# A change to a kernel

A Trainium2 kernel in raw Bass. Each change is traced through the code before it is run; then its result is given, and at the end why.

## The inputs

From the reference program:

~~~python
kernel_name = 'mk_sandwich_d2_jaxref_r8_67a172'
~~~

The reference program's inputs, by name, type and shape:

~~~text
L0_attn_x: float32 [16, 256, 128]
L0_attn_wq: float32 [128, 128]
L0_attn_wkv: float32 [256, 128]
L0_attn_wo: float32 [128, 128]
L0_attn_gamma: float32 [128]
L0_attn_beta: float32 [128]
L0_ffn_in_proj_w: float32 [384, 128]
L0_ffn_in_proj_b: float32 [384]
L0_ffn_out_w: float32 [128, 128]
L0_ffn_out_b: float32 [128]
L0_ffn_ln1_g: float32 [128]
L0_ffn_ln1_b: float32 [128]
L0_ffn_router_w: float32 [8, 128]
L0_ffn_router_b: float32 [8]
L0_ffn_w1: float32 [8, 128, 128]
L0_ffn_b1: float32 [8, 128]
L0_ffn_w2: float32 [8, 128, 128]
L0_ffn_b2: float32 [8, 128]
L0_ffn_ln2_g: float32 [128]
L0_ffn_ln2_b: float32 [128]
L1_attn_ln_g: float32 [128]
L1_attn_ln_b: float32 [128]
L1_attn_W_in: float32 [128, 256]
L1_attn_conv_w: float32 [128, 1, 4]
L1_attn_conv_b: float32 [128]
L1_attn_dt_w: float32 [128, 128]
L1_attn_dt_b: float32 [128]
L1_attn_B_w: float32 [128, 16]
L1_attn_C_w: float32 [128, 16]
L1_attn_log_A: float32 [128]
L1_attn_D_param: float32 [128]
L1_attn_W_out: float32 [128, 128]
L1_ffn_w1_w: float32 [512, 128]
L1_ffn_w1_s: float32 [512]
L1_ffn_w2_w: float32 [512, 128]
L1_ffn_w2_s: float32 [512]
L1_ffn_h1_w: float32 [512, 512]
L1_ffn_h1_s: float32 [512]
L1_ffn_h2_w: float32 [512, 512]
L1_ffn_h2_s: float32 [512]
L1_ffn_w3_w: float32 [128, 512]
L1_ffn_w3_s: float32 [128]
~~~

## The kernel

This version passes the check below. Parts that the changes do not touch are left out, as marked.

~~~python
from contextlib import ExitStack
import concourse.bass as bass
from concourse import mybir
F32 = mybir.dt.float32
BF16 = mybir.dt.bfloat16
F32R = mybir.dt.float32r
U32 = mybir.dt.uint32
ALU = mybir.AluOpType
ACT = mybir.ActivationFunctionType
AX = mybir.AxisListType
P = 128
D = 128
NB, NT = 16, 256
# ... lines 14 to 23 left out
HID = 4
# ... lines 25 to 30 left out
for _name, _n in (("bq", 1), ("bk", 1), ("bv", 1), ("b1", NE), ("ln_g", 1), ("ln_b", 1), ("conv_w", 4), ("conv_b", 1),
                  ("dt_b", 1), ("log_A", 1), ("D_param", 1), ("w1_s", HID), ("w2_s", HID), ("h1_s", HID), ("h2_s", HID)):
# ... lines 33 to 66 left out
class LayerNorm:
# ... lines 68 to 76 left out
    def stats(self, dve, chain, src, l):
        for b in range(self.k):
            last = dve.bn_stats(self.st[l][:, b, :], src(b))
        chain.link(last)
        for b in range(self.k):
            last = dve.bn_aggr(self.mv[l][:, b, :], self.st[l][:, b, :])
        last.then_inc(self.mv_ready, 1)
# ... lines 84 to 105 left out
def build(nc, a, out):
    with ExitStack() as ctx:
# ... lines 108 to 111 left out
        ps = ctx.enter_context(nc.psum_tensor("ps", [P, 8, 512], F32))
# ... lines 113 to 133 left out
        w_m1 = sb("w_m1", [P, HID * D])
        w_m2 = sb("w_m2", [P, HID * D])
        w_h1 = sb("w_h1", [P, HID, HID * D])
        w_h2 = sb("w_h2", [P, HID, HID * D])
# ... lines 138 to 141 left out
        hid = sb("hid", [P, HID, 4 * P])
        ctx.close()
        ctx = outer
        h0_h, h0_l = (sb(n, [P, HID, 4 * P], F32R) for n in ("h0_h", "h0_l"))
        w_m3 = sb("w_m3", [P, HID, D])
        w3_s = sb("w3_s", [P, HID, D])
# ... lines 148 to 215 left out
        a_ln1, a_ln2, a_ln3, b_ln0, b_ln1, b_ln2, b_ln3 = (
            LayerNorm(n, 2, sb, lambda m: outer.enter_context(nc.semaphore(m)))
# ... lines 218 to 220 left out
        wm_h, wm_l = (sb(n, [P, 2, HID * D], F32R) for n in ("wm_h", "wm_l"))
        wh_h, wh_l = (sb(n, [P, 2, HID, HID * D], F32R) for n in ("wh_h", "wh_l"))
        new = lambda m: outer.enter_context(nc.semaphore(m))
        c_ve, c_rs = ([sb(f"{n}{k}", [P, 2, 2]) for k in range(4)] for n in ("c_ve", "c_rs"))
        c_ln1, c_ln2 = (LayerNorm(n, 2, sb, new, 4) for n in ("c_ln1", "c_ln2"))
# ... lines 226 to 243 left out
        c_r = [sb(f"c_r{k}", [P, 2, D]) for k in range(4)]
        h1_h, h1_l = (sb(n, [P, HID, 4 * P], F32R) for n in ("h1_h", "h1_l"))
# ... lines 246 to 254 left out
        hid_behind = sb("hid_behind", [P, HID, 4 * P])
        ctx.close()
        ctx = outer
        last_weights = [(wm_h[:, 0, :], wm_l[:, 0, :], w_m1[:, :]), (wm_h[:, 1, :], wm_l[:, 1, :], w_m2[:, :])]
        for w, whole in ((0, w_h1), (1, w_h2)):
            last_weights += [(wh_h[:, w, m, :], wh_l[:, w, m, :], whole[:, m, :]) for m in range(HID)]
        loads = {
            "a": [(ident[:, :], "c_ident"), (headmask[:, :], "c_headmask"), (vmask[:, :], "c_vmask"),
                  (pp[:, :], "pp"), (wa[:, :, :], "wa")],
            "b": [(rows[:, :, :], "rows"), (stage_f[2][:, :], "c_same"), (stage_f[3][:, :, :], "c_negsel"), (wf[:, :, :], "wf"), (w_router[:, :], "w_router"), (w_e1[:, :, :], "w_e1"), (w_e2[:, :, :], "w_e2"),
                  (b_e2[:, :], "b_e2"), (router_b[:, :, :], "router_b"), (iota[:, :], "c_iota")],
            "c": [(w_in[:, :], "w_in"), (w_dt[:, :], "w_dt"), (w_b[:, :], "w_b"), (w_c[:, :], "w_c"),
                  (w_conv[:, :, :], "conv_r"), (w_bR[:, :, :], "w_bR"), (w_cR[:, :, :], "w_cR"), (w_out[:, :], "w_out"),
                  (bmask[:, :, :, :], "c_bmask"), (cmask[:, :], "c_cmask"), (first[:, :], "c_first")],
            "d": [(w_m1[:, :], "w_m1"), (w_m2[:, :], "w_m2"), (w_h1[:, :, :], "w_h1"), (w_h2[:, :, :], "w_h2"),
                  (w_m3[:, :, :], "w_m3"), (w3_s[:, :, :], "w3_s")],
        }
        W_ALL = {k: 16 * len(v) for k, v in loads.items()}
        W_ALL["a"] += 16 * 2
        SEMS = """a_xn a_xb a_t_ps a_xh a_xl b_xh b_xl a_qk_ps a_v_ps a_qT a_hbd a_vbd a_s_ps a_tau a_m_ps a_msgT a_y_ps
            a_y a_zn a_z a_o a_x a_stored b_xn b_xb b_t_ps b_qk_ps b_v_ps b_kT b_hbd b_vT b_vbd b_s_ps b_sm b_ex
            b_pT b_m_ps b_ctx b_ctxt_ps b_msgT b_y b_y_ps b_zn b_h b_ht_ps b_hT b_hTl b_l_ps b_lg b_le b_hot b_hott_ps b_hotT b_on b_z b_o
            b_x c_xn_ c_t_ps c_xT_ c_in_ps c_zs_ c_xs_ c_dt_ps c_b_ps c_c_ps c_zb_ c_sp_
            c_dt_ c_dec c_bcT c_prod c_g1_ps c_term c_ys c_xd c_cbd c_wall c_wt_ps c_u c_yi1 c_bbd c_xr c_br_ps c_wendT c_st_ps
            c_hs c_hct_ps c_hcT c_yi_ps c_y c_out_ps c_o_ c_x d_xn_ d_t_ps d_xh d_xl d_y_ps d_yr d_o_ d_x d_stored""".split()
        S = {n: sem(n) for n in SEMS}
        he_ps, he_ready, e_done = (sem(n) for n in ("he_ps", "he_ready", "e_done"))
        IN, DT, BR, STATE, PAIRS, BC = 0, 1, 2, 3, 4, 5
        NDB = 2 * NB // 4
        LAST = NDB - 1
        b_sum_read, split_done = sem("b_sum_read"), sem("split_done")
        LATE, HE, ACC = 4, 5, 7
        def msg_ps(b):
            return ps[:, b, 0:2 * G * (BLK + 4)].rearrange("p (k g c) -> p k g c", k=2, c=BLK + 4)
        m_gu_ps, m_gate, m_raw, m_high, m_h0, m_h1_ps, m_h1_high, m_h1, m_h2_ps, m_h2, m_split, m_low = (
            sem(n) for n in ("m_gu_ps", "m_gate", "m_raw", "m_high", "m_h0", "m_h1_ps", "m_h1_high", "m_h1", "m_h2_ps",
                             "m_h2", "m_split", "m_low"))
        def up_bank(b, m):
            if (b, m) in TAIL_UP:
                return TAIL_UP[b, m]
            return 6
        def hidden_bank(b, w, m):
# ... lines 297 to 308 stand in the diff
            return HE if n < -1 else 0
        def nth(b, m):
            return HID * b + m + 1
        x1 = nc.dram_tensor("x1", (NB, NT, D), F32, kind="Internal").ap()
        by_seq = lambda t: t.rearrange("b (h p) d -> (b h) p d", p=P)
        by_step = lambda t: t.rearrange("b (k s) d -> k s b d", s=8)
        def xblk(t, i, c):
            return t[:, bass.ds(i + c, 1), :].rearrange("p o d -> p (o d)")
        def heads(g):
            return slice(BLK * g, BLK * g + BLK)
        def pair_bank(t):
            return BR if t == 0 else BC
        def bank(l, b, lo=0, hi=512):
            return ps[:, 4 * l + b, lo:hi]
        block = ctx.enter_context(nc.Block())
        @block.sync
        def _(sp):
            def load(per, first, issue):
                for l in LANES:
                    issue(0, l)
                with sp.Fori(1, ITER) as i:
                    for l in LANES:
                        sp.wait_ge(x_loaded[l], i * (16 * per) + first)
                        issue(i, l)
            def weights(part):
                for dst, name in loads[part]:
                    sp.dma_start(dst, a[name]).then_inc(w_loaded[part], 16)
            def load_step(src):
                def issue(i, l):
                    for b in range(2):
                        sp.dma_start(xblk(xB, i * 4, 2 * l + b),
                                     by_step(src)[bass.ds(i * 4 + 2 * l + b, 1)].rearrange("o s b d -> (o s) b d")
                                     ).then_inc(x_loaded[l], 16)
                return issue
            for t in range(NB):
                if t >= 2:
                    sp.wait_ge(x_loaded[t % 2], 16 * (t // 2))
                sp.dma_start(x[:, 2 * t:2 * t + 2, :], by_seq(a["x"])[2 * t:2 * t + 2].rearrange("b p d -> p b d")
# ... lines 347 to 362 left out
        def _(pool):
# ... lines 364 to 476 left out
            def stored(t):
                pool.wait_ge(S["c_o_"], t + 1)
                xt = xB[:, 2 * t:2 * t + 2, :]
                pool.tensor_tensor(xt, xt, c_r[t % 4][:, :, :], ALU.add).then_inc(S["c_x"], 1)
# ... lines 481 to 487 left out
                pool.tensor_tensor(xt, xt, d_y[:, :, :], ALU.add).then_inc(S["d_x"], 1)
            def step_c(n, have):
                chain.clear()
                entering, leaving = block_of(n, 4), block_of(n, 7)
                if n == 0:
                    products(1)
                if have(-2):
                    c_ln2.rstd_and_shift(pool, chain, eps, half, minus, (n - 2) % 4, n - 1)
                if entering is not None:
                    input_scale(entering)
# ... lines 498 to 514 left out
            def tail():
                chain.clear()
                output_scale(LAST - 2)
                c_ln2.rstd_and_shift(pool, chain, eps, half, minus, (NB - 1) % 4, NB)
                stored(NB - 1)
                input_scale(LAST)
                for b in (LAST - 2, LAST - 1, LAST):
                    if b > LAST - 2:
# ... lines 523 to 543 left out
        def _(act):
# ... lines 545 to 713 left out
            def output_norm(t):
                m = t % 4
                c_ln2.apply_act(act, lambda b: c_r[m][:, b, :], lambda b: c_r[m][:, b, :], m, t + 1
                                ).then_inc(S["c_o_"], 1)
            def states_out(t):
                act.wait_ge(S["c_hct_ps"], t + 1)
                act.activation(flat3(hcT[t % 2][:, :, :]), ps[:, STATE, :], ACT.Copy).then_inc(S["c_hcT"], 1)
# ... lines 721 to 735 left out
                if place == 1 and n == NB - 1:
                    decays(0)
            def weight_heads(n):
                if n == 0:
                    act.wait_ge(w_loaded["d"], W_ALL["d"])
                    act.wait_ge(S["b_x"], NB)
                for hi, lo, w in last_weights[2 * n:2 * n + 2]:
                    act.activation(hi, w, ACT.Copy).then_inc(m_split, 1)
            def turned_tokens(b):
                act.wait_ge(S["d_t_ps"], b + 1)
                if b == 0:
                    act.wait_ge(m_low, 2)
                act.activation(d_xh[:, :], ps[:, turned_bank(b), :], ACT.Copy).then_inc(S["d_xh"], 1)
            def gated(b, m):
                act.wait_ge(m_gu_ps, nth(b, m))
                act.activation(gate[m % 2][:, :], ps[:, up_bank(b, m), :], ACT.Silu, scale=vec("w1_s", m)).then_inc(m_gate, 1)
            def high0(b, m):
                if b == 0 and m == 0:
                    act.wait_ge(m_low, 2 + HID)
                act.wait_ge(m_raw, nth(b, m))
                act.activation(h0_h[:, m, :], raw[m % 2][:, :], ACT.Copy).then_inc(m_high, 1)
            def hidden1(b, m):
                act.wait_ge(m_h1_ps, nth(b, m))
                if m >= 2:
                    act.wait_ge(m_h1, nth(b, m - 2))
                chain.link(act.activation(raw[m % 2][:, :], ps[:, hidden_bank(b, 0, m), :], ACT.Gelu, scale=vec("h1_s", m)))
                act.activation(h1_h[:, m, :], raw[m % 2][:, :], ACT.Copy).then_inc(m_h1_high, 1)
            def hidden2(b, m):
                act.wait_ge(m_h2_ps, nth(b, m))
                dst = hid_behind if b >= LAST - 1 else hid
                act.activation(dst[:, m, :], ps[:, hidden_bank(b, 1, m), :], ACT.Gelu, scale=vec("h2_s", m)).then_inc(m_h2, 1)
            def step_c(n, have):
                chain.clear()
                entering, middle, ending = block_of(n, 4), block_of(n, 5), block_of(n, 6)
                if n == 0:
                    in_and_out(1)
                if have(1):
                    parts_of_step(n + 1)
                if have(2):
# ... lines 775 to 797 stand in the diff
                if entering is not None:
                    turned_tokens(entering)
# ... lines 800 to 820 stand in the diff
                    hidden1(middle, 3)
                if have(2):
                    in_and_out(n + 2)
                if n < 5:
                    weight_heads(n)
# ... lines 826 to 837 stand in the diff
                hidden1(b, 0)
                hidden1(b, 1)
                turned_tokens(c)
                hidden1(b, 2)
                hidden1(b, 3)
                gated(c, 0)
                gated(c, 1)
                high0(c, 0)
                high0(c, 1)
                for m in range(HID):
                    hidden2(b, m)
                gated(c, 2)
                gated(c, 3)
                high0(c, 2)
                high0(c, 3)
                for m in range(HID):
                    hidden1(c, m)
                for m in range(HID):
                    hidden2(c, m)
            for n in range(-6, NB + 1):
                step_b(n, n % 4, within(n))
                fill(n, 1)
            for n in range(0, NB + 1):
                step_c(n, within(n))
            tail()
        @block.vector
        def _(dve):
            chain = Chain(dve, dve_chain)
            dve.wait_ge(w_loaded["a"], W_ALL["a"])
            dve.tensor_copy(band[:, :], stage_f[1][:, :]).then_inc(cast_ready, 1)
            def split(dst_h, dst_l, src, done, before):
                dve.tensor_copy(dst_h, src).then_inc(done, 1)
                dve.wait_ge(done, before + 1)
                dve.tensor_tensor(dst_l, src, dst_h.bitcast(F32), ALU.subtract).then_inc(done, 1)
            def low_part(l, b, n, high, done):
                dve.wait_ge(high, n)
                dve.tensor_tensor(xl[l][:, :], ps[:, b, 0:NT], xh[l][:, :].bitcast(F32), ALU.subtract).then_inc(done, 1)
            def values(l, b, done):
# ... lines 876 to 886 left out
            def step_a(n, l, have):
                chain.clear()
                o = 1 - l
                if have(-1):
# ... lines 891 to 895 left out
                    a_ln2.stats(dve, chain, lambda b: t_y[o][:, b, :], o)
# ... lines 897 to 905 left out
                if have(3):
                    dve.wait_ge(x_loaded[o], 16 * ((n + 3) // 2 + 1))
                    a_ln1.stats(dve, chain, lambda b: x[:, 2 * n + 6 + b, :], o)
# ... lines 909 to 913 left out
                if have(-1):
                    dve.wait_ge(S["a_z"], n)
                    a_ln3.stats(dve, chain, lambda b: t_z[o][:, b, :], o)
# ... lines 917 to 929 left out
            def late_filling(n, q, have):
# ... lines 931 to 934 left out
                b_ln1.stats(dve, chain, lambda b: t_y[l][:, b, :], l)
# ... lines 936 to 973 left out
                b_ln0.stats(dve, chain, lambda b: xblk(xB, n * 2, 12 + b), l)
# ... lines 975 to 987 left out
            def step_b(n, q, have):
# ... lines 989 to 995 left out
                if have(2):
# ... lines 997 to 1000 left out
                    b_ln1.stats(dve, chain, lambda b: t_y[l][:, b, :], l)
# ... lines 1002 to 1040 left out
                if have(-1):
                    dve.wait_ge(S["b_z"], n)
                    b_ln3.stats(dve, chain, lambda b: t_z[o][:, b, :], o)
                if have(6):
# ... lines 1045 to 1048 left out
                    b_ln0.stats(dve, chain, lambda b: xblk(xB, n * 2, 12 + b), l)
# ... lines 1050 to 1082 left out
                if have(0):
                    b_ln2.stats(dve, chain, lambda b: t_yo[l][:, b, :], l)
# ... lines 1085 to 1111 left out
            def terms(t, k):
                l = t % 2
                if k == 0:
                    dve.wait_ge(S["c_wall"], t + 1)
                    if t + 1 < NB:
                        dve.wait_ge(S["c_bcT"], t + 2)
                dve.wait_ge(S["c_g1_ps"], 2 * t + k + 1)
                w = wall[l][:, :, :, :].rearrange("p c s t -> p s c t")
                split = lambda v: v.rearrange("p s (g c) t -> p s g c t", g=4)[:, :, 2 * k:2 * k + 2]
                dve.tensor_tensor(split(term[l][:, 0:HALF * PAIR].rearrange("p (s c t) -> p s c t", s=HALF, t=CH)),
                                  split(w[:, HALF:CH]),
                                  ps[:, PAIRS:PAIRS + 2, 0:WIDE].rearrange("p g (s c t) -> p s g c t", s=HALF, t=CH), ALU.mult)
                dve.tensor_tensor(split(term[l][:, HALF * PAIR:].rearrange("p (s c t) -> p s c t", s=HALF, t=HALF)),
                                  split(w[:, 0:HALF, :, HALF:CH]),
                                  ps[:, PAIRS:PAIRS + 2, WIDE:BC_AT].rearrange("p g (s c t) -> p s g c t", s=HALF, t=HALF),
                                  ALU.mult).then_inc(S["c_term"], 1)
            def add_sums(t):
                l = t % 2
                dve.wait_ge(S["c_ys"], t + 1)
                dve.wait_ge(S["c_yi1"], t + 1)
                chain.link(dve.tensor_tensor(yi[l][:, :], yi[l][:, :], term[l][:, (HALF - 1) * PAIR:HALF * PAIR], ALU.add))
            def gated(t):
                l = t % 2
                dve.wait_ge(S["c_zs_"], t + 1)
                by_chunk = lambda v: v.rearrange("p (k s t) -> p k s t", k=2, t=CH)
                dve.tensor_tensor(ya[l][:, :].rearrange("p (k t s) -> p k s t", k=2, t=CH), by_chunk(yi[l][:, :]),
                                  by_chunk(zs[t % 4][:, :]), ALU.mult).then_inc(S["c_y"], 1)
# ... lines 1139 to 1146 left out
            def summed_steps(t):
                l = t % 2
                dve.tensor_tensor_scan(cdt[l][:, :], first[:, :], dt[l][:, :], 0.0, ALU.mult, ALU.add
                                       ).then_inc(S["c_dt_"], 1)
            def statistics(t):
                dve.wait_ge(S["b_x"], t + 1)
                c_ln1.stats(dve, chain, lambda b: xblk(xB, 2 * t, b), t % 4)
            def weighted_input(t):
                l = t % 2
                dve.tensor_tensor(wall[l][:, :, CH - 1, :], dt[l][:, :].rearrange("p (c t) -> p c t", t=CH),
                                  xs[l][:, :].rearrange("p (c t) -> p c t", t=CH), ALU.mult).then_inc(S["c_u"], 1)
# ... lines 1158 to 1165 left out
            def states(t):
                l = t % 2
                dve.wait_ge(S["c_st_ps"], t + 1)
                state = ps[:, STATE, :].rearrange("p (n c) -> p n c", c=NCH)
                chain.link(dve.tensor_tensor(hc[l][:, :, NB:NCH], hd[:, :, :], state[:, :, 0:NB], ALU.add))
                chain.link(dve.tensor_tensor(hd[:, :, :], hc[l][:, :, NB:NCH], decay(t, 1), ALU.mult))
                dve.tensor_tensor(hc[1 - l][:, :, 0:NB], hd[:, :, :], state[:, :, NB:NCH], ALU.add).then_inc(S["c_hs"], 1)
            def residual(t):
                m = t % 4
                dve.wait_ge(S["c_out_ps"], t + 1)
                dve.wait_ge(S["c_xr"], t + 1)
                if t >= 4:
                    dve.wait_ge(S["c_x"], t - 3)
                chain.link(dve.tensor_tensor(c_r[m][:, :, :], blocks(ps[:, DT, 0:NT]), c_xn[m][:, :, :], ALU.add))
            def inputs_by_chunk(t):
                dve.wait_ge(S["c_br_ps"], t + 1)
                dve.tensor_tensor(flat3(bbd[t % 2][:, :, :]), ps[:, BR, :], bmask[:, :, :, :].rearrange("p k n c -> p (k n c)"),
                                  ALU.mult).then_inc(S["c_bbd"], 1)
            def fill(n):
                if n == NB - 1:
# ... lines 1186 to 1188 left out
                    summed_steps(0)
                    weighted_input(0)
                    inputs_by_chunk(0)
            def tokens_in(b):
                dve.wait_ge(S["c_x"], 2 * b + 2)
                d_ln1.stats(dve, chain, lambda i: xblk(xB, 4 * b, i), 0)
            def tokens_normed(b):
                d_ln1.apply(dve, lambda i: d_xn[:, i, :], lambda i: xblk(xB, 4 * b, i), 0, b + 1).then_inc(S["d_xn_"], 1)
            def tokens_low(b):
                dve.wait_ge(S["d_xh"], b + 1)
                dve.tensor_tensor(d_xl[:, :], ps[:, turned_bank(b), :], d_xh[:, :].bitcast(F32), ALU.subtract
                                  ).then_inc(S["d_xl"], 1)
            def raised(b, m):
                dve.wait_ge(m_gate, nth(b, m))
                if m >= 2:
                    dve.wait_ge(m_h0, nth(b, m - 2))
                elif b >= 1:
                    dve.wait_ge(m_h1, nth(b - 1, m + 2))
                dve.scalar_tensor_tensor(out=raw[m % 2][:, :], in0=ps[:, up_bank(b, m) + 1, :], scalar=vec("w2_s", m),
                                         in1=gate[m % 2][:, :], op0=ALU.mult, op1=ALU.mult).then_inc(m_raw, 1)
            def low0(b, m):
                if b == 0 and m == 0:
                    dve.wait_ge(m_low, 2 + 2 * HID)
                dve.wait_ge(m_high, nth(b, m))
                dve.tensor_tensor(h0_l[:, m, :], raw[m % 2][:, :], h0_h[:, m, :].bitcast(F32), ALU.subtract).then_inc(m_h0, 1)
            def low1(b, m):
                dve.wait_ge(m_h1_high, nth(b, m))
                dve.tensor_tensor(h1_l[:, m, :], raw[m % 2][:, :], h1_h[:, m, :].bitcast(F32), ALU.subtract).then_inc(m_h1, 1)
            def scaled(b):
                dve.wait_ge(S["d_y_ps"], b + 1)
                if b >= 1:
                    dve.wait_ge(S["d_x"], b)
                dve.tensor_tensor(flat3(d_y[:, :, :]), ps[:, last_bank(b), :], flat3(w3_s[:, :, :]), ALU.mult
                                  ).then_inc(S["d_yr"], 1)
            def tokens_out(b):
                dve.wait_ge(S["d_yr"], b + 1)
                d_ln2.stats(dve, chain, lambda i: d_y[:, i, :], 0)
            def output_normed(b):
                d_ln2.apply(dve, lambda i: d_y[:, i, :], lambda i: d_y[:, i, :], 0, b + 1).then_inc(S["d_o_"], 1)
            def step_c(n, have):
                chain.clear()
                entering, middle, ending, leaving = (block_of(n, k) for k in (4, 5, 6, 7))
                if entering is not None:
                    tokens_in(entering)
                if have(2):
# ... lines 1234 to 1239 stand in the diff
                if have(0):
                    decay_products(n)
# ... lines 1242 to 1307 stand in the diff
            def tail():
# ... lines 1309 to 1315 stand in the diff
                low0(b, 1)
                raised(b, 3)
                low0(b, 2)
                low0(b, 3)
                output_normed(b - 1)
                tokens_in(c)
                low1(b, 0)
                tokens_normed(c)
                low1(b, 1)
                tokens_low(c)
                low1(b, 2)
                low1(b, 3)
                raised(c, 0)
                raised(c, 1)
                low0(c, 0)
                low0(c, 1)
                raised(c, 2)
                raised(c, 3)
                low0(c, 2)
                low0(c, 3)
                scaled(b)
                tokens_out(b)
                for m in range(HID):
                    low1(c, m)
                output_normed(b)
                scaled(c)
                tokens_out(c)
                output_normed(c)
            for n in range(-6, NB + 1):
                if NB - 3 <= n < NB - 1:
                    conv_input(n - (NB - 3))
                step_b(n, n % 4, within(n))
                if NB - 5 <= n < NB - 1:
                    statistics(n - (NB - 5))
            for n in range(0, NB + 1):
                step_c(n, within(n))
            tail()
        @block.tensor
        def _(pe):
# ... lines 1355 to 1486 left out
            def step_b(n, q, have):
# ... lines 1488 to 1560 left out
                if have(3):
                    if have(1):
                        pe.wait_ge(S["b_hotT"], n + 2)
                    elif have(2):
# ... lines 1565 to 1585 left out
            def step_size(t):
                if t >= 3:
                    pe.wait_ge(c_ln2.mv_ready, t - 2)
                if t >= 1:
                    pe.wait_ge(S["c_cbd"], t)
                pe.matmul(ps[:, DT, 0:NT], w_dt[:, :], xs[t % 2][:, :], start=True, stop=True).then_inc(S["c_dt_ps"], 1)
            def turned_input(t):
                if t >= 1:
                    pe.wait_ge(S["c_zs_"], t)
                turn(IN, c_xq[t % 2], 2, S["c_xn_"], t + 1, S["c_t_ps"])
            def from_states(t):
                l = t % 2
                pe.wait_ge(S["c_hcT"], t + 1)
                pe.wait_ge(S["c_cbd"], t + 1)
                by_group = lambda v: v.rearrange("p (c g t) -> p g c t", g=4, t=CH)
                for g in range(4):
                    last = pe.matmul(by_group(ps[:, STATE, 0:NT])[:, g], hcT[l][:, g, :], by_group(cbd[l][:, :])[:, g],
                                     start=True, stop=True)
                last.then_inc(S["c_yi_ps"], 1)
            def outputs_by_chunk(t):
                pe.wait_ge(S["c_zb_"], t + 1)
                pe.matmul(ps[:, DT, NT:2 * NT], flat3(w_cR[:, :, :]), xs[t % 2][:, :], start=True, stop=True
                          ).then_inc(S["c_c_ps"], 1)
            def convolved(t):
                l = t % 2
                if t == 0:
                    pe.wait_ge(zero_ready, 2)
                pe.wait_ge(S["c_xT_"], t + 1)
                by_chunk = lambda v: v.rearrange("p (c t) -> p c t", t=CH)
                for k in range(4):
                    pe.matmul(by_chunk(ps[:, IN, 0:NT]), w_conv[:, k, :], c_xT[l][:, :, k:k + CH],
                              start=(k == 0), stop=(k == 3))
                pe.matmul(by_chunk(ps[:, IN, NT:2 * NT]), w_in[:, D:2 * D], c_xT[l][:, :, 3:3 + CH],
                          start=True, stop=True).then_inc(S["c_in_ps"], 1)
            def chunk_weights(t):
                pe.wait_ge(S["c_wall"], t + 1)
                if t >= 1:
                    pe.wait_ge(S["c_yi1"], t)
                for c in range(2):
                    last = pe.transpose(ps[:, STATE, P * c:P * c + P],
                                        wall[t % 2][:, 16 * c:16 * c + 16, :, CH - 1].rearrange("p c s -> p (c s)"), ident[:, :])
# ... lines 1627 to 1632 stand in the diff
                last.then_inc(S["c_br_ps"], 1)
            def chunk_states(t):
                l = t % 2
                pe.wait_ge(S["c_bbd"], t + 1)
                pe.wait_ge(S["c_wendT"], t + 1)
                for c in range(2):
                    dst = ps[:, STATE, :].rearrange("p (n c) -> p n c", c=NCH)[:, :, 16 * c:16 * c + 16]
                    last = pe.matmul(dst, wendT[l][:, c, :], bbd[l][:, c, :].rearrange("p (n c) -> p n c", c=16),
                                     start=True, stop=True)
                last.then_inc(S["c_st_ps"], 1)
            def projected(t):
                pe.wait_ge(S["c_y"], t + 1)
                if t + 2 < NB:
                    pe.wait_ge(S["c_cbd"], t + 3)
                out_tokens(DT, ya[t % 2], w_out[:, :], S["c_out_ps"])
            def pairs(t, k):
                l = t % 2
                if k == 0:
                    pe.wait_ge(S["c_prod"], t + 1)
                if t == 0 and k == 0:
                    pe.wait_ge(b_sum_read, NB)
                else:
                    pe.wait_ge(S["c_term"], 2 * t + k)
                for g in range(2):
                    part = heads(2 * k + g)
                    last = pe.matmul(ps[:, PAIRS + g, 0:BC_AT], ones[part, :], prod[l][part, :], start=True, stop=True)
                last.then_inc(S["c_g1_ps"], 1)
            def turned_states(t):
                pe.wait_ge(S["c_hs"], t + 1)
                for g in range(4):
                    last = pe.transpose(ps[:, STATE, P * g:P * g + P],
                                        flat3(hc[t % 2][:, :, :]).rearrange("p (m g) -> p g m", g=4)[:, g, :], ident[:, :])
                last.then_inc(S["c_hct_ps"], 1)
            def fill(n, place):
                if place == 0 and n == NB - 3:
                    turned_input(0)
                if place == 1 and n == NB - 3:
                    convolved(0)
                if place == 0 and n == NB - 2:
                    in_and_out(0)
                    step_size(0)
                    turned_input(1)
                if place == 1 and n == NB - 2:
                    outputs_by_chunk(0)
                    convolved(1)
                    inputs_by_chunk(0)
            def gate_and_up(b, m):
                if m == 0:
# ... lines 1681 to 1689 stand in the diff
                cols = slice(P * m, P * m + P)
                for w in range(2):
                    last = product(ps[:, up_bank(b, m) + w, :], wm_h[:, w, cols], wm_l[:, w, cols], d_xh[:, :], d_xl[:, :], True)
                last.then_inc(m_gu_ps, 1)
            def hidden(b, w, m):
                src_h, src_l, ready, done = ((h0_h, h0_l, m_h0, m_h1_ps), (h1_h, h1_l, m_h1, m_h2_ps))[w]
                if m == 0:
                    if b == 0:
                        pe.wait_ge(m_low, 2 + HID * (w + 1))
                    pe.wait_ge(ready, nth(b, HID - 1))
                elif m >= 2 and b < LAST - 1:
                    pe.wait_ge((m_h1_high, m_h2)[w], nth(b, m - 2))
                for k in range(HID):
                    last = product(ps[:, hidden_bank(b, w, m), :], wh_h[:, w, k, P * m:P * m + P],
                                   wh_l[:, w, k, P * m:P * m + P], src_h[:, k, :], src_l[:, k, :], k == 0)
# ... lines 1705 to 1710 stand in the diff
                        last = pe.matmul(ps[:, last_bank(b), P * c:P * c + P], src[:, k, P * c:P * c + P], w_m3[:, k, :],
                                         start=(k == 0), stop=(k == HID - 1))
                last.then_inc(S["d_y_ps"], 1)
            def tokens_turned(b):
                if 1 <= b < LAST:
                    pe.wait_ge(m_h2, nth(b - 1, HID - 2))
                turn(turned_bank(b), d_xn, 4, S["d_xn_"], b + 1, S["d_t_ps"])
            def step_c(n, have):
                entering, middle, ending = block_of(n, 4), block_of(n, 5), block_of(n, 6)
                if have(1):
                    in_and_out(n + 1)
                    step_size(n + 1)
                if have(2):
                    turned_input(n + 2)
                if have(-1):
# ... lines 1726 to 1754 stand in the diff
                if ending is not None:
# ... lines 1756 to 1767 stand in the diff
                    hidden(middle, 0, 2)
# ... lines 1769 to 1779 stand in the diff
                tokens_turned(c)
                hidden(b, 0, 2)
                hidden(b, 0, 3)
                gate_and_up(c, 0)
                gate_and_up(c, 1)
                for m in range(HID):
                    hidden(b, 1, m)
                gate_and_up(c, 2)
                gate_and_up(c, 3)
                last_product(b)
                for m in range(HID):
                    hidden(c, 0, m)
                for m in range(HID):
                    hidden(c, 1, m)
                last_product(c)
            for n in range(-6, NB + 1):
                step_b(n, n % 4, within(n))
            pairs(0, 0)
            for n in range(0, NB + 1):
                step_c(n, within(n))
            tail()
def lay_out(inp):
    import numpy as np
    f = np.float32
    v = {k: np.asarray(t) for k, t in inp.items()}
    p = np.arange(P)
    r = {"x": v["L0_attn_x"]}
    wkv = v["L0_attn_wkv"].reshape(16, 2, HD, D)
    by_head = lambda t: t.reshape(D, G, 4, HD).transpose(0, 2, 1, 3).reshape(D, D)
    r["wa"] = np.stack([v["L0_attn_wq"].T, wkv[:, 0].reshape(D, D).T, by_head(wkv[:, 1].reshape(D, D).T),
                        v["L0_attn_wo"].T], 1)
    wi = v["L0_ffn_in_proj_w"]
    r["wf"] = np.stack([wi[0:D].T, wi[D:2 * D].T, by_head(wi[2 * D:].T), v["L0_ffn_out_w"].T], 1)
    r["w_router"] = v["L0_ffn_router_w"].T
    r["w_e1"] = v["L0_ffn_w1"].transpose(2, 0, 1)
    r["w_e2"] = v["L0_ffn_w2"].transpose(2, 0, 1)
    r["b_e2"] = v["L0_ffn_b2"]
    r["rows"] = np.broadcast_to(np.stack([v[n] for n in (
        "L0_attn_gamma", "L0_attn_beta", "L0_ffn_out_b", "L0_ffn_ln1_g", "L0_ffn_ln1_b", "L0_ffn_ln2_g",
# ... lines 1819 to 1821 left out
    blk = lambda t: t.reshape(HID, P).T
# ... lines 1823 to 1837 left out
    for n, k in (("w_h1", "h1_w"), ("w_h2", "h2_w"), ("w_m3", "w3_w")):
        t = v["L1_ffn_" + k].T
        r[n] = t.reshape(HID, P, t.shape[1]).transpose(1, 0, 2)
    r["w3_s"] = np.broadcast_to(v["L1_ffn_w3_s"][None, None, :], (P, HID, D))
# ... lines 1842 to 1870 left out
~~~

## The check

Each version is built for the chip and then run in the instruction-level simulator with its race detector on. The run must end, and the outputs must be finite and agree with the reference within bounds. A version can fail by a data race, a semaphore race, a deadlock, NaN or inf, wrong values, a read of memory that it has not written, or a refusal by the build. The simulator fills memory that was never written with NaN and refuses most reads of bytes that still belong to an earlier tile.

## Change 1, to the kernel above

~~~diff
--- before.py
+++ after.py
@@ -297,12 +297,12 @@
             if b >= LAST - 1:
                 return TAIL_HIDDEN[b - LAST + 1][w][m]
             return 6 + m % 2
-        TAIL_UP = {(LAST - 1, 1): 4, (LAST - 1, 2): 2, (LAST - 1, 3): 0, (LAST, 0): 2, (LAST, 1): 4, (LAST, 2): 2, (LAST, 3): 4}
+        TAIL_UP = {(LAST - 1, 2): 4, (LAST - 1, 3): 2, (LAST, 0): 2, (LAST, 1): 4, (LAST, 2): 2, (LAST, 3): 4}
         TAIL_HIDDEN = (((6, 7, 0, 1), (6, 7, 0, 1)), ((7, 0, 1, 2), (3, 4, 5, 7)))
         def turned_bank(b):
             return 2 if b == LAST else 6
         def last_bank(b):
-            return {LAST - 1: 6, LAST: 0}.get(b, 7)
+            return {LAST - 1: 6, LAST: 0}.get(b, BR)
         def block_of(n, behind):
             return (n - behind) // 2 if n >= behind and (n - behind) % 2 == 0 and n <= NB else None
         def qkv(n):
@@ -775,23 +775,19 @@
                     transposed_input(n + 2)
                 if have(1):
                     log_part(n + 1)
-                if middle is not None:
-                    gated(middle, 0)
                 if have(0):
                     skip_path(n)
                 if middle is not None:
-                    high0(middle, 0)
-                    gated(middle, 1)
+                    high0(middle, 1)
+                    gated(middle, 2)
                 if ending is not None:
                     hidden2(ending, 0)
                 if have(2):
                     normed(n + 2)
                 if ending is not None:
                     hidden2(ending, 1)
-                if have(0) and middle is None:
+                if middle is None and have(0):
                     chunk_weights(n)
-                if middle is not None:
-                    high0(middle, 1)
                 if ending is not None:
                     hidden2(ending, 2)
                     hidden2(ending, 3)
@@ -800,21 +796,29 @@
                 if have(2):
                     silus(n + 2)
                 if middle is not None:
-                    gated(middle, 2)
+                    high0(middle, 2)
+                    gated(middle, 3)
                     if have(0):
                         chunk_weights(n)
-                    high0(middle, 2)
-                    gated(middle, 3)
                     high0(middle, 3)
+                if entering is not None:
+                    gated(entering, 0)
+                    if have(-2):
+                        output_norm(n - 2)
+                    if have(0):
+                        states_out(n)
+                    gated(entering, 1)
                 if have(1):
                     decays(n + 1)
+                if entering is not None:
+                    high0(entering, 0)
                 if middle is not None:
                     hidden1(middle, 0)
-                if have(-2):
+                if entering is None and have(-2):
                     output_norm(n - 2)
                 if middle is not None:
                     hidden1(middle, 1)
-                if have(0):
+                if entering is None and have(0):
                     states_out(n)
                 if middle is not None:
                     hidden1(middle, 2)
@@ -826,12 +830,9 @@
             def tail():
                 chain.clear()
                 b, c = LAST - 1, LAST
-                gated(b, 0)
                 output_norm(NB - 1)
-                gated(b, 1)
-                high0(b, 0)
+                high0(b, 1)
                 gated(b, 2)
-                high0(b, 1)
                 gated(b, 3)
                 high0(b, 2)
                 high0(b, 3)
@@ -1234,6 +1235,8 @@
                     conv_input(n + 2)
                 if leaving is not None:
                     tokens_out(leaving)
+                if middle is not None:
+                    raised(middle, 1)
                 if ending is not None:
                     low1(ending, 2)
                     low1(ending, 3)
@@ -1242,66 +1245,53 @@
                 if have(-1):
                     from_states(n - 1)
                 if middle is not None:
-                    raised(middle, 0)
+                    low0(middle, 0)
+                    low0(middle, 1)
+                    raised(middle, 2)
                 if have(0):
                     terms(n, 0)
-                if entering is None and middle is None and have(0):
-                    terms(n, 1)
-                if entering is None and middle is None and have(-1):
-                    add_sums(n - 1)
                 if have(1):
                     step_size(n + 1)
-                if middle is not None:
-                    low0(middle, 0)
-                    raised(middle, 1)
                 if entering is not None:
                     tokens_normed(entering)
                 if have(1):
                     outputs_by_chunk(n + 1)
-                if (entering is not None or middle is not None) and have(0):
+                if middle is not None:
+                    low0(middle, 2)
+                    if have(1):
+                        summed_steps(n + 1)
+                    raised(middle, 3)
+                if have(0):
                     terms(n, 1)
                 if middle is not None:
-                    low0(middle, 1)
-                if entering is None and middle is None and have(-1):
-                    gated(n - 1)
-                if have(1):
+                    low0(middle, 3)
+                elif have(1):
                     summed_steps(n + 1)
-                if n < 4 and have(4):
-                    statistics(n + 4)
-                if have(1):
-                    weighted_input(n + 1)
-                if middle is not None:
-                    raised(middle, 2)
-                if (entering is not None or middle is not None) and have(-1):
+                if have(-1):
                     add_sums(n - 1)
                     gated(n - 1)
-                if middle is not None:
-                    low0(middle, 2)
-                    raised(middle, 3)
+                if have(1):
+                    weighted_input(n + 1)
                 if leaving is not None:
                     output_normed(leaving)
                 if have(0):
                     carried(n)
-                if n < 4 and have(-1):
+                if have(1):
+                    inputs_by_chunk(n + 1)
+                if have(-1):
                     residual(n - 1)
-                if have(0) and n < 4:
-                    states(n)
-                if have(1):
-                    inputs_by_chunk(n + 1)
-                if middle is not None:
-                    low0(middle, 3)
-                if n >= 4 and have(-1):
-                    residual(n - 1)
-                if have(0) and n >= 4:
+                if have(0):
                     states(n)
                 if entering is not None:
                     tokens_low(entering)
+                if have(4):
+                    statistics(n + 4)
+                if entering is not None:
+                    raised(entering, 0)
+                if have(-1):
+                    c_ln2.stats(dve, chain, lambda b: c_r[(n - 1) % 4][:, b, :], (n - 1) % 4)
                 if ending is not None:
                     scaled(ending)
-                if n >= 4 and have(4):
-                    statistics(n + 4)
-                if have(-1):
-                    c_ln2.stats(dve, chain, lambda b: c_r[(n - 1) % 4][:, b, :], (n - 1) % 4)
                 if middle is not None:
                     low1(middle, 0)
                     low1(middle, 1)
@@ -1309,7 +1299,6 @@
                 chain.clear()
                 b, c = LAST - 1, LAST
                 tokens_out(b - 1)
-                raised(b, 0)
                 raised(b, 1)
                 low0(b, 0)
                 raised(b, 2)
@@ -1627,6 +1616,8 @@
                 last.then_inc(S["c_wt_ps"], 1)
             def inputs_by_chunk(t):
                 pe.wait_ge(*((S["c_bbd"], t) if t >= 1 else (S["c_bcT"], 1)))
+                if t >= 8 and t % 2 == 0:
+                    pe.wait_ge(S["d_yr"], t // 2 - 3)
                 for c in range(2):
                     last = pe.matmul(ps[:, BR, NT * c:NT * c + NT], xs[t % 2][:, P * c:P * c + P], flat3(w_bR[:, :, :]),
                                      start=True, stop=True)
@@ -1681,9 +1672,9 @@
                     if b == 0:
                         pe.wait_ge(m_low, 2)
                     pe.wait_ge(S["d_xl"], b + 1)
-                    if b >= 1:
-                        pe.wait_ge(S["d_yr"], min(b, LAST - 1))
-                elif b < LAST - 1:
+                    if 1 <= b < LAST:
+                        pe.wait_ge(m_h2, nth(b - 1, HID - 1))
+                elif b < LAST - 1 or b == LAST - 1 and m == 1:
                     pe.wait_ge(m_raw, nth(b, m - 1))
                 elif b == LAST and m >= 2:
                     pe.wait_ge(m_raw, nth(b, m - 2))
@@ -1705,6 +1696,8 @@
                 last.then_inc(done, 1)
             def last_product(b):
                 pe.wait_ge(m_h2, nth(b, HID - 1))
+                if b < LAST - 1:
+                    pe.wait_ge(S["c_bbd"], min(2 * b + 8, NB))
                 src = hid_behind if b >= LAST - 1 else hid
                 for c in range(4):
                     for k in range(HID):
@@ -1726,29 +1719,31 @@
                     from_states(n - 1)
                 if ending is not None:
                     hidden(ending, 1, 0)
-                if have(0):
-                    pairs(n, 1)
                 if have(1):
                     outputs_by_chunk(n + 1)
                 if middle is not None:
-                    gate_and_up(middle, 1)
+                    gate_and_up(middle, 2)
                 if have(2):
                     convolved(n + 2)
                 if middle is not None:
-                    gate_and_up(middle, 2)
+                    if have(1):
+                        inputs_by_chunk(n + 1)
+                    gate_and_up(middle, 3)
+                if have(0):
+                    pairs(n, 1)
                 if ending is not None:
                     hidden(ending, 1, 1)
                 if have(0):
                     chunk_weights(n)
-                if have(1):
+                if middle is None and have(1):
                     inputs_by_chunk(n + 1)
-                if middle is not None:
-                    gate_and_up(middle, 3)
                 if ending is not None:
                     hidden(ending, 1, 2)
                 if have(0):
                     chunk_states(n)
                 if middle is not None:
+                    if have(1):
+                        pairs(n + 1, 0)
                     hidden(middle, 0, 0)
                 if have(-1):
                     projected(n - 1)
@@ -1756,12 +1751,10 @@
                     hidden(ending, 1, 3)
                 if entering is not None:
                     tokens_turned(entering)
-                if have(1):
+                if middle is None and have(1):
                     pairs(n + 1, 0)
                 if middle is not None:
                     hidden(middle, 0, 1)
-                if ending is not None:
-                    last_product(ending)
                 if have(0):
                     turned_states(n)
                 if middle is not None:
@@ -1769,11 +1762,15 @@
                     hidden(middle, 0, 3)
                 if entering is not None:
                     gate_and_up(entering, 0)
+                if ending is not None:
+                    last_product(ending)
+                if entering is not None:
+                    gate_and_up(entering, 1)
             def tail():
                 b, c = LAST - 1, LAST
                 pe.wait_ge(c_ln2.mv_ready, NB)
                 pe.wait_ge(S["c_term"], 2 * NB)
-                for m in range(1, HID):
+                for m in range(2, HID):
                     gate_and_up(b, m)
                 hidden(b, 0, 0)
                 hidden(b, 0, 1)
~~~

### Trace

1. The diff, in order.
- `TAIL_UP` drops (6,1), which now takes the default banks 6 and 7. (6,2) moves to banks 4 and 5, and (6,3) to banks 2 and 3. `last_bank` for b < 6 moves from bank 7 to `BR` = 2.
- ACT: `gated(b,0)`, `gated(b,1)` and `high0(b,0)` move to the preceding even step, as `entering`. `output_norm`, `states_out` and `chunk_weights` are re-placed, and the tail loses what was hoisted.
- DVE: `raised(b,0)` moves to the even step and `raised(b,1)` to the start of the odd one. `terms`, `summed_steps`, `residual` and `statistics` are reordered, and the tail loses `raised(b,0)`.
- PE: `inputs_by_chunk` gains a `d_yr` wait. `gate_and_up` at m=0 swaps its `d_yr` wait for an `m_h2` wait. (6,1) gains an `m_raw` wait. `last_product` gains a `c_bbd` wait and moves after `gate_and_up(entering,0)`. The tail's gate loop starts at m=2.

2. Trips. NB=16, NDB=8, LAST=7. `entering` is (n-4)/2 on n=4..16 (blocks 0..6), `middle` is n=5..15 (0..5), `ending` is n=6..16 (0..5). At n=16, entering=6 and ending=5, while `have(-1)` holds for block 15.

3. Does an even step deadlock?
- DVE `tokens_low(entering)` waits for `d_xh`, which ACT `turned_tokens` gives early. PE `gate_and_up(entering,0)` waits for `d_xl` and `m_h2`; `hidden2(ending,3)` precedes `turned_tokens` on ACT.
- ACT `gated(entering,0)` gives `m_gate`, DVE `raised(entering,0)` gives `m_raw`, PE `gate_and_up(entering,1)` follows, then `gated(entering,1)`.
- `output_norm` and `states_out` between the two need earlier DVE and PE work (`turned_states` precedes the gates on PE).
- `last_product(b)` at n=2b+6 waits for `c_bbd` ≥ 2b+8 = n+2, capped at NB = 16 for b=5. For b ≤ 4 DVE `inputs_by_chunk(n+1)` gives it earlier in step n; for b=5 the 16 was already given at n=14.
- No cycle appears in the printed lines.

4. Does an odd step deadlock, say n=7 with middle=1?
- DVE `raised(1,1)` needs `gated(1,1)`, issued at n=6. PE `gate_and_up(1,2)` waits for `raised(1,1)`, which lets `gated(1,2)` and then `raised(1,2)` run before `terms(7,0)`.
- `gate_and_up(1,3)` needs `raised(1,2)`. `pairs(7,1)` follows it and needs `terms(7,0)`.
- DVE `raised(1,3)` precedes `terms(7,1)` and needs only gate 3. `low0(1,3)` needs `high0(1,3)`, behind ACT `chunk_weights(7)`, whose PE part follows `pairs(7,1)`. That last is fed by `terms(7,0)`.
- The order closes.

5. Banks 6 and 7 with the early gates. `gate_and_up(b,0)` overwrites bank 7, last filled by `hidden(b-1,1,3)`. The new `pe.wait_ge(m_h2, nth(b - 1, HID - 1))` waits for that ACT read. `gate_and_up(b,1)` writes 6 and 7 again after `m_raw` of (b,0). The `scalar_tensor_tensor` there read bank 7, and its own input came from the ACT read of bank 6. Closed, including (6,1) through the added clause.

6. Shared weights: `high0(0,0)` now runs at n=4 and waits for `m_low` ≥ 6. `weight_heads` at n=0, 1 and 2 supplies six splits before it, so the wait is met. Where `raw` and `gate` live is left out.

7. Bank 2 in the loop.
- `last_product(0)` at n=6 writes it after `c_bbd` ≥ 8, so the read of `inputs_by_chunk(7)` is over.
- The next writer is `inputs_by_chunk(8)` at n=7, which waits for `d_yr` ≥ 8//2-3 = 1, that is `scaled(0)`. At t=14 the wait is for 4, that is `scaled(3)` of n=12.
- `last_product(4)` at n=14 is followed by `last_product(5)` at n=16. Between them `projected(15)` waits for `c_y` = 16, which DVE gives at n=16, after `scaled(4)` of n=14.
- The loop is closed.

8. Bank 2 after the loop. `last_product(5)` at n=16 leaves its result in bank 2, and `scaled(5)` reads `ps[:, last_bank(b), :]` there. Which PE instruction writes bank 2 next? `TAIL_UP` gives (6,3) the value 2, so `gate_and_up(6,3)` in the tail writes banks 2 and 3. What orders it after `scaled(5)`?
- Inside `gate_and_up` with b=6, m=3: m is not 0; `b < LAST - 1 or b == LAST - 1 and m == 1` is false; `b == LAST and m >= 2` is false. No wait is executed, nor for m=2.
- The tail's own waits are `c_ln2.mv_ready` ≥ 16 and `c_term` ≥ 32. DVE at n=16 runs `tokens_low(6)`, `raised(6,0)`, `c_ln2.stats` for block 15, then `scaled(5)`. The sixteenth `mv_ready` comes from those stats, just before `scaled(5)`; `c_term` = 32 came at n=15.
- `gate_and_up(6,1)`, after `last_product(5)` on PE, waits for `m_raw` of (6,0), also earlier on DVE than `scaled(5)`.
- `scaled(5)` raises `d_yr` to 6. The printed PE waits on `d_yr` are now only those of `inputs_by_chunk`, with at most 4. The removed `pe.wait_ge(S["d_yr"], min(b, LAST - 1))` used to hold PE at 6 for b=6.
- So the PE write of (6,3) and the DVE read by `scaled(5)` touch the same bytes of bank 2 with no edge between them. `gate_and_up(6,2)` stands between in issue time, which is spacing and not a wait.

9. Is `gate_and_up(6,2)` in banks 4 and 5 sound? `c_term` = 32 covers the last `terms` read of `PAIRS` and `PAIRS+1`. Bank 3 under (6,3): `projected(15)` behind `c_y` comes after the state bank's last use. These close.

10. Block 7's gate at m=0 lost its `d_yr` wait. It writes banks 2 and 3 after `d_xl` = 8, which DVE raises after `raised(6,3)`, and by then `scaled(5)` is past too. Closed; the gap is only at (6,3).

11. Weighing: no deadlock, bad operand or space growth was found. The one fault is in bank 2 at the loop's end: `scaled(5)` reads what `gate_and_up(6,3)` overwrites, unordered in the program. The Trainium skill's PSUM page says a PE write and a VectorE read of one bank × quadrant at once is a collision, to be guarded by a semaphore. In time the read may well finish first, so values could be right, but a race detector that follows waits should report it. The forecast is a data race on PSUM.

Verdict before the run: it fails with a data race (chance of passing: 10 in 100).

### Result

The version failed with a data race.

~~~text
PsumBankConflict: PSUM bank conflict (core 0): DVE READ(ps) and the earlier PE WRITE(ps) both use PSUM bank 2, partitions 0-31, and nothing orders them: the earlier instruction is PE instruction #4977 and engine DVE is only synchronized with PE instructions through #4962.
Prior Instruction I-13399 :  PE Matmult out=[dt.float32@ps_set+1024:[[4096, 128], [1, 512]]] in=[dt.float32r@d_xl_set:[[512, 128], [1, 512]], dt.float32r@wm_h_set+384:[[1024, 128], [1, 128]]] start_tensor_calc=False stop_tensor_calc=True tile_size=(128, 128) tile_position=(0, 0) 
Current Instruction I-7189 : DVE TensorTensor wait:S[d_x]>=5 out=[dt.float32@d_y_set:[[512, 128], [1, 512]]] in=[dt.float32@ps_set+1024:[[4096, 128], [1, 512]], dt.float32@w3_s_set:[[512, 128], [1, 512]]] op=AluOpType.mult  update:S[d_yr]++1
~~~

## Trying a fix

Step 8 found this fault. The PE write at `ps` +1024 with `wm_h` +384 is `gate_and_up(6,3)`; the DVE read is `scaled(5)`, synchronized through PE #4962, before write #4977. The `last_bank` change to `BR` exposed it; PE must wait for `d_yr` 6 before that gate.

~~~diff
--- before.py
+++ after.py
@@ -1772,4 +1772,6 @@
                 pe.wait_ge(S["c_term"], 2 * NB)
                 for m in range(2, HID):
+                    if m == HID - 1:
+                        pe.wait_ge(S["d_yr"], LAST - 1)
                     gate_and_up(b, m)
                 hidden(b, 0, 0)
~~~

The wait puts every bank 2 write of block 6 after `scaled(5)`. That needs `last_product(5)`, already issued, and `d_x` 5 from block 4, so no cycle appears. The next `d_yr` increment needs `last_product(6)`, behind the wait. Later writers of bank 2 follow in PE order. The remaining risk is a second fault in the tail, where the failing run had not yet checked everything, or in the left-out buffer placement. Chance of passing: 85 in 100.

The patched version passed the check.

The pass confirms that the wait for `d_yr` ≥ 6 orders `gate_and_up(6,3)` after `scaled(5)` in the simulator; the patched version was not run on a chip. It cures the fault and leaves `gate_and_up(6,2)` free. What it gives up is the overlap of `gate_and_up(6,3)` and the PE work behind it with `scaled(5)`. The `last_bank` move acts together with the changed `TAIL_UP` entry `(LAST - 1, 3): 2` and the dropped wait.

## Why change 1 failed

The deciding rule comes from the message and the Trainium skill's PSUM page: PE and VectorE on one bank × quadrant need a semaphore. Before the change `last_product(5)` used bank 7 and `gate_and_up(6,3)` bank 0, and the removed `d_yr` wait held the next writer of bank 7. By that page a chip could be harmed too: an overlap raises `PSUM_COLLISION`, and an early overwrite destroys the result.

The trace in hindsight. Step 8 decided it, and its values 16, 32, 6 and 4 recount correctly. The guess in step 11, "the read may well finish first", did not hold in this run: the message has the PE write as the earlier instruction.

Step 6 rested on left-out lines: `weight_heads` raises `m_split`, while the increments of `m_low` are not printed. The slots of `raw` and `gate` were also left open there. Step 4 says that `raised(1,3)` "needs only gate 3"; for m ≥ 2 it also waits for `m_h0` of (1,1), which `low0(1,1)` raises earlier on DVE, so the order still closes. The patched version differs from the failing one only by the one wait and passes the check, which settles the doubts about deadlock and about banks 4, 5, 6 and 7 in the simulator. The runs showed no second fault.

To carry over. When a change moves a result into another PSUM bank, find the next writer of that bank, both in the loop and after it. If it runs on another engine than the last reader, its waits must reach the last reader's own increment or one that is ordered after that read. An increment that comes before the read on the same engine does not order it.
